# A change to a kernel

A Trainium2 kernel in raw Bass. Each change is traced through the code before it is run; then its result is given, and at the end why.

## The inputs

From the reference program:

~~~python
kernel_name = 'mk_flamingo_gated_d4_seqx_r8_b01a31'
~~~

The reference program's inputs, by name, type and shape:

~~~text
x: float32 [2, 512, 128]
ctx_768: float32 [2, 154, 96]
mask_1x1xSxS2_bk0: bool [1, 1, 512, 154]
g_xattn: float32 [4]
g_ffn: float32 [4]
L0_xattn_Wq: float32 [128, 1024]
L0_xattn_Wk: float32 [96, 1024]
L0_xattn_Wv: float32 [96, 1024]
L0_xattn_Wo: float32 [1024, 128]
L0_xattn_bo: float32 [128]
L0_ffn_weight: float32 [128, 128]
L0_ffn_bias: float32 [128]
L1_xattn_ln_gamma: float32 [128]
L1_xattn_ln_beta: float32 [128]
L1_xattn_Wq: float32 [128, 1024]
L1_xattn_Wkv: float32 [96, 2048]
L1_xattn_Wo: float32 [1024, 128]
L1_xattn_bo: float32 [128]
L1_ffn_sim_matrix: float32 [128, 16]
L1_ffn_gates: float32 [16]
L1_ffn_q_proj: float32 [16, 128, 64]
L1_ffn_k_proj: float32 [16, 128, 64]
L1_ffn_v_proj: float32 [16, 128, 64]
L1_ffn_o_proj: float32 [16, 64, 128]
L2_xattn_Wq: float32 [128, 128]
L2_xattn_Wk: float32 [128, 96]
L2_xattn_Wv: float32 [128, 96]
L2_xattn_Wo: float32 [128, 128]
L2_xattn_bo: float32 [128]
L2_ffn_shared_up: float32 [2, 64, 128]
L2_ffn_shared_down: float32 [2, 128, 64]
L2_ffn_routed_up: float32 [16, 64, 128]
L2_ffn_routed_down: float32 [16, 128, 64]
L2_ffn_router_w: float32 [16, 128]
L3_xattn_w_q: float32 [128, 128]
L3_xattn_b_q: float32 [128]
L3_xattn_w_k: float32 [96, 128]
L3_xattn_b_k: float32 [128]
L3_xattn_w_v: float32 [96, 128]
L3_xattn_b_v: float32 [128]
L3_xattn_w_o: float32 [128, 128]
L3_xattn_b_o: float32 [128]
L3_ffn_W_r: float32 [128, 128]
L3_ffn_W_k: float32 [128, 128]
L3_ffn_W_v: float32 [128, 128]
L3_ffn_mu_r: float32 [128]
L3_ffn_mu_k: float32 [128]
~~~

## The kernel

This version passes the check below. Parts that the changes do not touch are left out, as marked.

~~~python
import numpy as np
import concourse.bass as bass
from concourse import mybir
from concourse.alu_op_type import AluOpType as ALU
F32 = mybir.dt.float32
BF16 = mybir.dt.bfloat16
F16 = mybir.dt.float16
FP8 = mybir.dt.float8e4
U8 = mybir.dt.uint8
ACT = mybir.ActivationFunctionType
AX = mybir.AxisListType
P = 128
B, SEQ, C = 2, 512, 128
TILES = B * SEQ // P
TPB = SEQ // P
KEYS, KPAD = 154, 160
KREM = KPAD - P
CTX = 96
NE = 16
LN_EPS = 1e-5
LOWEST = -1e30
MASKED_ROW = 1e29
HEADS = [16, 16, 4, 16]
DIM = [64, 64, 32, 8]
UNITS = [h // 4 for h in HEADS]
UNIT0 = [TILES * sum(UNITS[:l]) for l in range(4)]
SCALE = [1.0 / float(np.sqrt(np.float32(d))) for d in DIM]
W128 = {}
W96 = {}
ROWS = {}
def _lay(table, items):
    at = 0
    for name, n in items:
        table[name] = (at, n)
        at += n
    return at
# ... lines 37 to 44 left out
GROUP_AT = [0]
for _g in W128_GROUPS:
    GROUP_AT.append(GROUP_AT[-1] + sum(n for _, n in _g))
GROUP_SHIFT = [0, 0, W128["wqT0"][0] - GROUP_AT[2], W128["wqT0"][0] + GROUP_AT[3] - GROUP_AT[2] - GROUP_AT[3]]
# ... lines 49 to 52 left out
NROWS = _lay(ROWS, [("g", 8), ("bo0", C), ("bo1", C), ("bo2", C), ("bo3", C), ("ffn_bias", C), ("gates", NE)])
def build(nc, x, w128, w96, rows, mask, cf32, cbf, out):
    def sb(name, shape, dt=F32):
        return nc.alloc_sbuf_tensor(name, shape, dt)
    sems = {}
    def sem(name):
        sems[name] = nc.alloc_semaphore(name)
        return sems[name]
    X = sb("X", [P, TILES, C])
    w128_sb = sb("w128_sb", [P, NW128_SB])
    w96_sb = sb("w96_sb", [P, NW96])
# ... lines 64 to 71 left out
    G = [sb(f"G{s}", [P, B, 16, KEYS]) for s in range(2)]
    VOM = [sb(f"VOM{s}", [P, B, 16, C]) for s in range(2)]
    VOR = [sb(f"VOR{s}", [P, B, 4, C]) for s in range(2)]
    KT = sb("KT", [P, 2, B, KPAD])
    VT = sb("VT", [P, 2, B, KPAD])
# ... lines 77 to 80 left out
    xn = sb("xn", [P, 2, C])
    xT = sb("xT", [P, 2, C])
    qT = sb("qT", [P, 2, C])
    E = sb("E", [P, 2, 4, KEYS])
    NM = sb("NM", [P, 2, 4, P])
    NR = sb("NR", [P, 2, 4, KREM])
# ... lines 87 to 90 left out
    PTM = sb("PTM", [P, 2, 4, P])
    PTR = sb("PTR", [P, 2, P])
# ... lines 93 to 98 left out
    YT = sb("YT", [P, B, 1 + SEQ])
# ... lines 100 to 113 left out
    bank = [nc.alloc_psum_tensor(f"bank{i}", [P, 512], F32) for i in range(8)]
    def w(name, n=None, off=0):
        at, size = W128[name]
        at += GROUP_SHIFT[max(i for i in range(4) if at >= GROUP_AT[i])]
        return w128_sb[:, at + off:at + off + (size if n is None else n)]
    def wc(name, n=None, off=0):
        at, size = W96[name]
        return w96_sb[0:CTX, at + off:at + off + (size if n is None else n)]
    at = W96["wk0"][0]
    ys, PC, PCT, ge = (w96_sb[:, at + i * 2 * SEQ:at + (i + 1) * 2 * SEQ].rearrange("p (s n) -> p s n", s=2) for i in range(4))
    def row(name):
        at, size = ROWS[name]
        return rows_sb[:, at:at + size]
    ident = cf_sb[:, 0:P]
    hm3 = cf_sb[:, P:P + 16]
    hm2 = cf_sb[:, P + 16:P + 20]
    identb = cb_sb[:, 0:P]
    causal = cb_sb[:, P:2 * P]
    sel1 = cb_sb[0:96, 2 * P:2 * P + NE * P].rearrange("p (e m) -> p e m", e=NE)
    sel2 = cb_sb[0:96, 2 * P + NE * P:].rearrange("p (e m) -> p e m", e=8)
    in_x, in_rows, in_c, in_mask, in_96 = (sem(n) for n in ("in_x", "in_rows", "in_c", "in_mask", "in_96"))
    in_w = [sem(f"in_w{i}") for i in range(4)]
    out_done = sem("out_done")
    names = ("setup_pool", "mask_ready", "tgh_ready", "tg_ready", "botg_ready", "w8_step", "w8_ready",
             "kv_psum", "kt_sb", "vt_sb", "g_psum", "g_sb", "vo_psum", "vom_sb", "vor_sb", "km_sb",
             "stats", "mvs", "ves", "rstds", "lnout", "xt_psum", "xt_sb", "q_psum", "q_sb",
             "scores", "rawmax", "negmax", "exps", "recips", "probs", "pt_psum", "ptm_sb", "ptr_sb", "pv", "xbias", "xupd",
             "f8", "f8b", "f8t_psum", "f8t_sb", "f0_psum", "f0_16", "f0_b",
             "y_psum", "y_sb", "sq", "sqs", "rns", "lg_psum", "gate", "gate_act", "rw_ready", "rwt_psum", "t3_step", "t3_ready",
             "r_psum", "ys_ready", "qkv_psum", "qkv_sb", "cs", "cmax", "cexp", "cnorm", "ct_psum", "ct_sb", "ca_psum", "cr", "adup_ready",
             "at_psum", "at_sb", "o_psum", "sim_sq", "sim_psum", "sim_ve", "sim_pw", "sim_ready", "sg_e", "sg_1", "sg_ready",
             "up_psum", "gelu_ready", "f3_a", "f3_b", "f3_rk", "f3_th", "f3_relu", "f3_k2", "f3_v", "f3_u")
    S = {n: sem(n) for n in names}
    def ln_index(phase, t, second=False):
        base = {"a0": 0, "f0": 8, "a1": 16, "f1": 32, "a2": 40, "f2": 48, "a3": 56, "f3": 64}[phase]
        return base + (2 * t + second if phase == "a1" else t)
    PHASES = ["a0", "f0", "a1", "f1", "a2", "f2", "a3", "f3"]
    def dve_ln_stats(dve, n, src):
        dve.bn_stats(st6[:, n % 2, :], src).then_inc(S["stats"], 1)
        dve.wait_ge(S["stats"], n + 1)
        dve.bn_aggr(mv[:, n % 2, :], st6[:, n % 2, :]).then_inc(S["mvs"], 1)
    def pool_ln(pool, n):
        pool.wait_ge(S["mvs"], n + 1)
        pool.tensor_scalar(ve[:, n % 2, :], mv[:, n % 2, 1:2], LN_EPS, 1.0, ALU.add, ALU.mult).then_inc(S["ves"], 1)
        pool.wait_ge(S["ves"], n + 1)
        pool.tensor_tensor(rstd[:, n % 2, :], ve[:, n % 2, :], half[:, :], ALU.pow).then_inc(S["rstds"], 1)
    def dve_ln_apply(dve, n, src, dst):
        dve.wait_ge(S["rstds"], n + 1)
        dve.tensor_scalar(dst, src, mv[:, n % 2, 0:1], rstd[:, n % 2, :], ALU.subtract, ALU.mult).then_inc(S["lnout"], 1)
    KV0 = [0, 8, 16, 17, 18]
    def pe_pre16(pe, l):
        g = G[l % 2]
        for blk in range(8):
            n = KV0[l] + blk
            if n >= 1:
                pe.wait_ge(S["kt_sb"], n)
                pe.wait_ge(S["vt_sb"], n)
            pe.matmul(bank[0][:, 0:B * KPAD], wc(f"wk{l}", 128, 128 * blk), wc("ctx"), start=True, stop=True)
            pe.matmul(bank[1][:, 0:B * KPAD], wc(f"wv{l}", 128, 128 * blk), wc("ctx"), start=True, stop=True).then_inc(S["kv_psum"], 1)
            pe.wait_ge(S["kt_sb"], n + 1)
            if n >= 1:
                pe.wait_ge(S["g_sb"], n)
            for j in range(2):
                r = slice(64 * j, 64 * j + 64)
                mm = pe.matmul(bank[2 + j][:, 0:B * KEYS], w(f"wqT{l}", 128, 128 * blk)[r, :], KT[r, n % 2, :, 0:KEYS],
                               start=True, stop=True)
            mm.then_inc(S["g_psum"], 1)
            pe.wait_ge(S["vt_sb"], n + 1)
            if n >= 1:
                pe.wait_ge(S["vom_sb"], n)
            if n >= 2 and blk % 2 == 0:
                pe.wait_ge(S["vor_sb"], n // 2)
            for j in range(2):
                r = slice(64 * j, 64 * j + 64)
                wo = w(f"wo{l}", 128, 128 * blk)[r, :]
                for b in range(B):
                    pe.matmul(bank[4 + 2 * j][:, b * C:(b + 1) * C], VT[r, n % 2, b, 0:P], wo, start=True, stop=True)
                    q = 32 * (2 * (blk % 2) + j)
                    mm = pe.matmul(bank[5 + 2 * j][q:q + 32, b * C:(b + 1) * C], VT[r, n % 2, b, P:KPAD], wo, start=True, stop=True)
            mm.then_inc(S["vo_psum"], 1)
    def act_pre16(act, l):
        for blk in range(8):
            n = KV0[l] + blk
            act.wait_ge(S["kv_psum"], n + 1)
            if n >= 2:
                act.wait_ge(S["g_psum"], n - 1)
            act.activation(KT[:, n % 2, :, :], bank[0][:, 0:B * KPAD].rearrange("p (b k) -> p b k", b=B), ACT.Copy, scale=SCALE[l]).then_inc(S["kt_sb"], 1)
            act.wait_ge(S["g_psum"], n + 1)
            for j in range(2):
                a = act.activation(G[l % 2][:, :, 2 * blk + j, :], bank[2 + j][:, 0:B * KEYS].rearrange("p (b k) -> p b k", b=B), ACT.Copy)
            a.then_inc(S["g_sb"], 1)
    def dve_pre16(dve, l):
        for blk in range(8):
            n = KV0[l] + blk
            dve.wait_ge(S["kv_psum"], n + 1)
            if n >= 2:
                dve.wait_ge(S["vo_psum"], n - 1)
            dve.tensor_copy(VT[:, n % 2, :, :], bank[1][:, 0:B * KPAD].rearrange("p (b k) -> p b k", b=B)).then_inc(S["vt_sb"], 1)
            dve.wait_ge(S["vo_psum"], n + 1)
            for j in range(2):
                last = dve.tensor_copy(VOM[l % 2][:, :, 2 * blk + j, :], bank[4 + 2 * j][:, 0:B * C].rearrange("p (b c) -> p b c", b=B))
            last.then_inc(S["vom_sb"], 1)
            if blk % 2:
                for h in range(4):
                    r = slice(32 * h, 32 * h + 32)
                    last = dve.tensor_copy(VOR[l % 2][r, :, blk // 2, :], bank[5 + 2 * (h % 2)][r, 0:B * C].rearrange("p (b c) -> p b c", b=B))
                last.then_inc(S["vor_sb"], 1)
    def pe_pre1(pe, l):
        n = KV0[l]
        pe.wait_ge(S["kt_sb"], n)
        pe.wait_ge(S["vt_sb"], n)
        if l == 2:
            pe.wait_ge(S["exps"], 2 + UNIT0[2])
            pe.wait_ge(S["ptm_sb"], UNIT0[2])
        pe.matmul(bank[0][:, 0:B * KPAD], wc(f"wk{l}"), wc("ctx"), start=True, stop=True)
        pe.matmul(bank[1][:, 0:B * KPAD], wc(f"wv{l}"), wc("ctx"), start=True, stop=True).then_inc(S["kv_psum"], 1)
        pe.wait_ge(S["vt_sb"], n + 1)
        pe.wait_ge(S["km_sb"], l - 1)
        for b in range(B):
            for g in range(UNITS[l]):
                k = KM0[l] + b * UNITS[l] + g
                pe.wait_ge(S["vom_sb"], 16 + k)
                pe.wait_ge(S["vor_sb"], 8 + k)
                wom = ge_wo(4 * g, 4)
                pe.matmul(bank[2][:, :], VT[:, n % 2, b, 0:P], wom, start=True, stop=True)
                for j in range(4):
                    mm = pe.matmul(bank[3][32 * j:32 * j + 32, 0:C], VT[:, n % 2, b, P:KPAD], ge_wo(4 * g + j, 1), start=True, stop=True)
                mm.then_inc(S["vo_psum"], 1)
    KM0 = [0, 0, 0, 2]
    def ge_wo(h, n):
        buf = (ys, PC, PCT, ge)[h // 4]
        return buf[:, 0, (h % 4) * C:(h % 4 + n) * C]
    def act_pre1(act, l):
        n = KV0[l]
        act.wait_ge(S["kv_psum"], n + 1)
        bias = w("bk3") if l == 3 else 0.0
        act.activation(KT[:, n % 2, :, :], bank[0][:, 0:B * KPAD].rearrange("p (b k) -> p b k", b=B), ACT.Identity,
                       bias=bias).then_inc(S["kt_sb"], 1)
    def dve_pre1(dve, l):
# ... lines 253 to 256 left out
        if l == 3:
            dve.tensor_scalar(VT[:, n % 2, :, :], vsrc, w("bv3"), None, ALU.add).then_inc(S["vt_sb"], 1)
        else:
            dve.tensor_copy(VT[:, n % 2, :, :], vsrc).then_inc(S["vt_sb"], 1)
        for g in range(UNITS[l]):
            last = dve.tensor_tensor(ge_wo(4 * g, 4).rearrange("p (h c) -> p h c", h=4),
                                     w(f"wo{l}").unsqueeze(1).to_broadcast([P, 4, C]),
                                     hm[:, 4 * g:4 * g + 4].unsqueeze(2).to_broadcast([P, 4, C]), ALU.mult)
        last.then_inc(S["km_sb"], 1)
        dve.wait_ge(S["kt_sb"], n + 1)
        for b in range(B):
            last = dve.tensor_tensor(G[l % 2][:, b, 0:HEADS[l], :],
                                     KT[:, n % 2, b, 0:KEYS].unsqueeze(1).to_broadcast([P, HEADS[l], KEYS]),
                                     hm.unsqueeze(2).to_broadcast([P, HEADS[l], KEYS]), ALU.mult)
        last.then_inc(S["g_sb"], 1)
        for b in range(B):
            for g in range(UNITS[l]):
                k = KM0[l] + b * UNITS[l] + g
                dve.wait_ge(S["vo_psum"], 16 + k + 1)
                dve.tensor_copy(VOM[l % 2][:, b, 4 * g:4 * g + 4, :], bank[2][:, :].rearrange("p (h c) -> p h c", h=4)).then_inc(S["vom_sb"], 1)
                dve.tensor_copy(VOR[l % 2][:, b, g, :], bank[3][:, 0:C]).then_inc(S["vor_sb"], 1)
    def sview(u):
        return [bank[2 * (u % 2) + i] for i in range(2)]
    def pe_scores(pe, l, t, g):
        u = UNIT0[l] + UNITS[l] * t + g
        a = TILES * l + t
        pe.wait_ge(S["exps"], u + 1)
        if g == 0:
            pe.wait_ge(S["q_sb"] if l >= 2 else S["xt_sb"], (a + 1) if l < 2 else (a - 2 * TILES + 1))
            if t == 0:
                pe.wait_ge(S["g_sb"], KV0[l + 1])
                if l == 1:
                    pe.wait_ge(S["mask_ready"], 1)
        lhs = (qT if l >= 2 else xT)[:, t % 2, :]
        for i in range(2):
            dst = sview(u)[i][:, 0:2 * KEYS]
            h = 4 * g + 2 * i
            mm = pe.matmul(dst, lhs, G[l % 2][:, t // TPB, h:h + 2, :], start=True, stop=(l != 1))
            if l == 1:
                mm = pe.matmul(dst, identb, maskb[:, t % TPB, :].unsqueeze(1).to_broadcast([P, 2, KEYS]),
                               start=False, stop=True)
        mm.then_inc(S["scores"], 1)
    def dve_max(dve, l, t, g):
        u = UNIT0[l] + UNITS[l] * t + g
        dve.wait_ge(S["scores"], u + 1)
        dve.wait_ge(S["exps"], u + 1)
        for i in range(2):
            last = dve.tensor_reduce((nmr if l == 1 else nm)[:, u % 2, 2 * i:2 * i + 2],
                                     sview(u)[i][:, 0:2 * KEYS].rearrange("p (h k) -> p h k", h=2), AX.X, ALU.max, negate=True)
        if l == 1:
            last.then_inc(S["rawmax"], 1)
            dve.wait_ge(S["rawmax"], u - UNIT0[1] + 1)
            last = dve.tensor_scalar(nm[:, u % 2, :], nmr[:, u % 2, :], MASKED_ROW, None, ALU.min)
        last.then_inc(S["negmax"], 1)
    def act_exp(act, l, t, g):
        u = UNIT0[l] + UNITS[l] * t + g
        act.wait_ge(S["negmax"], u + 1)
        if u >= 2:
            act.wait_ge(S["probs"], u - 1)
        for j in range(4):
            a = act.activation(E[:, u % 2, j, 0:KEYS], sview(u)[j // 2][:, (j % 2) * KEYS:(j % 2 + 1) * KEYS], ACT.Exp,
                               bias=nm[:, u % 2, j:j + 1], accum_out=rs[:, u % 2, j:j + 1])
        a.then_inc(S["exps"], 1)
    def dve_norm(dve, l, t, g):
        u = UNIT0[l] + UNITS[l] * t + g
        dve.wait_ge(S["exps"], u + 3)
        dve.reciprocal(rr[:, u % 2, :], rs[:, u % 2, :]).then_inc(S["recips"], 1)
        dve.wait_ge(S["recips"], u + 1)
        dve.wait_ge(S["pt_psum"], u + 1)
        r = rr[:, u % 2, :].unsqueeze(2)
        dve.tensor_tensor(NM[:, u % 2, :, :], E[:, u % 2, :, 0:P], r.to_broadcast([P, 4, P]), ALU.mult)
        dve.tensor_tensor(NR[:, u % 2, :, 0:KEYS - P], E[:, u % 2, :, P:KEYS], r.to_broadcast([P, 4, KEYS - P]), ALU.mult).then_inc(S["probs"], 1)
    def pe_turn(pe, l, t, g):
        u = UNIT0[l] + UNITS[l] * t + g
        pe.wait_ge(S["probs"], u + 1)
        pe.wait_ge(S["ptm_sb"], u + 2)
        pe.wait_ge(S["ptr_sb"], u + 2)
        for j in range(4):
            pe.transpose(bank[4][:, j * P:(j + 1) * P], NM[:, u % 2, j, :], ident)
        pe.transpose(bank[5][:, 0:P], NR[:, u % 2, :, :], ident).then_inc(S["pt_psum"], 1)
    def act_ptm(act, l, t, g):
        u = UNIT0[l] + UNITS[l] * t + g
        act.wait_ge(S["pt_psum"], u + 3)
        act.wait_ge(S["pv"], u + 1)
        act.activation(PTM[:, u % 2, :, :], bank[4][:, :].rearrange("p (j q) -> p j q", j=4), ACT.Copy).then_inc(S["ptm_sb"], 1)
    def dve_ptr(dve, l, t, g):
        u = UNIT0[l] + UNITS[l] * t + g
        dve.wait_ge(S["pt_psum"], u + 3)
        dve.wait_ge(S["pv"], u + 1)
        dve.tensor_copy(PTR[:, u % 2, :], bank[5][:, 0:P]).then_inc(S["ptr_sb"], 1)
    def pe_pv(pe, l, t, g):
        u = UNIT0[l] + UNITS[l] * t + g
        a = TILES * l + t
        if g == 0:
            pe.wait_ge(S["xupd"], XUPD[l] + t + 2)
            if t == 0:
                pe.wait_ge(S["vom_sb"], [8, 16, 18, 26][l])
                pe.wait_ge(S["vor_sb"], [4, 8, 10, 18][l])
        pe.wait_ge(S["ptm_sb"], u + 3)
        pe.wait_ge(S["ptr_sb"], u + 3)
        o = bank[7][:, 0:C]
        for j in range(4):
            pe.matmul(o, PTM[:, u % 2, j, :], VOM[l % 2][:, t // TPB, 4 * g + j, :], start=(g == 0 and j == 0), stop=False)
        pe.matmul(o, PTR[:, u % 2, :], VOR[l % 2][:, t // TPB, g, :], start=False, stop=(g == UNITS[l] - 1)).then_inc(S["pv"], 1)
    XUPD = [0, 16, 26, 36]
    XDONE = {"a0": 10, "f0": 18, "a1": 26, "f1": 28, "a2": 36, "f2": 38, "a3": 46}
    def pool_xbias(pool, l, t):
        n = ln_index(f"a{l}", t)
        pool.wait_ge(S["lnout"], n + 1)
        if l == 0 and t == 0:
            pool.wait_ge(S["botg_ready"], 4)
        pool.tensor_tensor(X[:, t, :], X[:, t, :], bo_tg[:, l, :], ALU.add).then_inc(S["xbias"], 1)
    def dve_xupd(dve, l, t):
        a = TILES * l + t
        dve.wait_ge(S["pv"], 2 + UNIT0[l] + UNITS[l] * (t + 1))
        dve.wait_ge(S["xbias"], a + 1)
        dve.scalar_tensor_tensor(X[:, t, :], bank[7][:, 0:C], tg[:, l:l + 1], X[:, t, :],
                                 ALU.mult, ALU.add).then_inc(S["xupd"], 1)
    def xready(l, t):
        if l == 0:
            return None
        if l == 1:
            return XDONE["a0"] + t + 1
        return XDONE[f"a{l - 1}"] + t // TPB + 1
    def dve_a_stats(dve, l, t):
        if xready(l, t):
            dve.wait_ge(S["xupd"], xready(l, t))
        elif t == 0:
            dve.wait_ge(in_x, 16)
        dve_ln_stats(dve, ln_index(f"a{l}", t), X[:, t, :])
    def dve_a_apply(dve, l, t):
        n = ln_index(f"a{l}", t)
        a = TILES * l + t
        dve.wait_ge(S["xt_psum"], a + 1)
        dve_ln_apply(dve, n, X[:, t, :], xn[:, t % 2, :])
        if l == 1:
            dve.wait_ge(S["lnout"], n + 1)
            dve_ln_stats(dve, n + 1, xn[:, t % 2, :])
            dve_ln_apply(dve, n + 1, xn[:, t % 2, :], xn[:, t % 2, :])
    def pool_a(pool, l, t):
        n = ln_index(f"a{l}", t)
        pool_ln(pool, n)
        if l == 1:
            pool_ln(pool, n + 1)
        pool_xbias(pool, l, t)
    def pe_xT(pe, l, t):
        n = ln_index(f"a{l}", t, second=(l == 1))
        a = TILES * l + t
        pe.wait_ge(S["lnout"], n + 1)
        if a >= 1:
            pe.wait_ge(S["xt_sb"], a)
        if a > 2 * TILES:
            pe.wait_ge(S["q_sb"], a - 2 * TILES)
        pe.transpose(bank[6][:, 0:P], xn[:, t % 2, :], ident).then_inc(S["xt_psum"], 1)
    def act_xT(act, l, t):
        a = TILES * l + t
        act.wait_ge(S["xt_psum"], a + 3)
        if l < 2:
            if a >= 2:
                act.wait_ge(S["scores"], UNIT0[l] + UNITS[l] * t - UNITS[l] if t >= 1 else UNIT0[l] - UNITS[l - 1])
        elif a - 2 * TILES >= 2:
            act.wait_ge(S["q_psum"], a - 2 * TILES - 1)
        src = bank[6][:, 0:P]
        if l == 1:
            act.activation(xT[:, t % 2, :], src, ACT.Identity, bias=w("beta"), scale=w("gamma")).then_inc(S["xt_sb"], 1)
        else:
            act.activation(xT[:, t % 2, :], src, ACT.Copy).then_inc(S["xt_sb"], 1)
    def pe_q(pe, l, t):
        pe.wait_ge(S["xt_sb"], TILES * l + t + 1)
        pe.matmul(bank[6][:, 0:P], w(f"wq{l}"), xT[:, t % 2, :], start=True, stop=True).then_inc(S["q_psum"], 1)
    def act_q(act, l, t):
        q = TILES * (l - 2) + t
        act.wait_ge(S["q_psum"], q + 1)
        if q >= 2:
            act.wait_ge(S["scores"], UNIT0[l] + UNITS[l] * (t - 1) if t >= 1 else UNIT0[l] - UNITS[l - 1])
        src = bank[6][:, 0:P]
        if l == 3:
            act.activation(qT[:, t % 2, :], src, ACT.Identity, bias=bq_s[:, :], scale=SCALE[l]).then_inc(S["q_sb"], 1)
        else:
            act.activation(qT[:, t % 2, :], src, ACT.Copy, scale=SCALE[l]).then_inc(S["q_sb"], 1)
    bq_s = sb("bq_s", [P, 1])
    def units(l):
        return [(t, g) for t in range(TILES) for g in range(UNITS[l])]
    def attention(l, eng, kind):
        us = units(l)
        n = len(us)
        per = UNITS[l]
        def prep(t, part):
            if t >= TILES:
                return
            if kind == "dve" and part == 0:
                dve_a_stats(eng, l, t)
            if kind == "pool" and part == 0:
                pool_a(eng, l, t)
            if kind == "dve" and part == 1:
                dve_a_apply(eng, l, t)
            if kind == "pe" and part == 2:
                pe_xT(eng, l, t)
            if kind == "act" and part == 2:
                act_xT(eng, l, t)
            if kind == "pe" and part == 3 and l >= 2:
                pe_q(eng, l, t)
            if kind == "act" and part == 3 and l >= 2:
                act_q(eng, l, t)
        for part in range(4):
            prep(0, part)
        for i in range(n + 3):
            if 3 <= i and kind == "dve" and us[i - 3][1] == per - 1:
                dve_xupd(eng, l, us[i - 3][0])
            if 1 <= i <= n and kind == "dve":
                dve_norm(eng, l, *us[i - 1])
            if 2 <= i <= n + 1:
                if kind == "dve":
                    dve_ptr(eng, l, *us[i - 2])
                if kind == "act":
                    act_ptm(eng, l, *us[i - 2])
            if i < n:
                t, g = us[i]
                if kind == "pe":
                    pe_scores(eng, l, t, g)
                if kind == "dve":
                    dve_max(eng, l, t, g)
                if kind == "act":
                    act_exp(eng, l, t, g)
                if per == 1:
                    for part in range(4):
                        prep(t + 1, part)
                else:
                    prep(t + 1, g)
            if 2 <= i <= n + 1 and kind == "pe":
                pe_pv(eng, l, *us[i - 2])
            if 1 <= i <= n and kind == "pe":
                pe_turn(eng, l, *us[i - 1])
    def dve_f0(dve):
        for t in range(TILES):
            n = ln_index("f0", t)
            dve.wait_ge(S["xupd"], 2 + t + 1)
            dve_ln_stats(dve, n, X[:, t, :])
            dve_ln_apply(dve, n, X[:, t, :], xn[:, t % 2, :])
            dve.wait_ge(S["lnout"], n + 1)
            dve.tensor_copy(x8[:, t % 2, :], xn[:, t % 2, :], saturate=False).then_inc(S["f8"], 1)
            dve.wait_ge(S["f8"], t + 1)
            if t >= 2:
                dve.wait_ge(S["f8t_psum"], t - 1)
            dve.tensor_copy(x8b[:, t % 2, :], x8[:, t % 2, :]).then_inc(S["f8b"], 1)
            if t >= 1:
                dve_f0_out(dve, t - 1)
        dve_f0_out(dve, TILES - 1)
    def dve_f0_out(dve, t):
        dve.wait_ge(S["f0_psum"], t + 1)
        dve.tensor_copy(u16[:, t % 2, :], bank[2 + t % 2][:, 0:C]).then_inc(S["f0_16"], 1)
        dve.wait_ge(S["f0_16"], t + 1)
        dve.tensor_tensor(ub[:, t % 2, :], u16[:, t % 2, :], row("ffn_bias"), ALU.add).then_inc(S["f0_b"], 1)
        dve.wait_ge(S["f0_b"], t + 1)
        dve.scalar_tensor_tensor(X[:, t, :], ub[:, t % 2, :], tg[:, 4:5], X[:, t, :], ALU.mult, ALU.add).then_inc(S["xupd"], 1)
    f0T = [bank[i][:, 0:64].bitcast(BF16) for i in range(2)]
    def pe_f0(pe):
        pe.wait_ge(S["w8_ready"], 1)
        pe.wait_ge(S["exps"], 2 + UNIT0[1])
        for t in range(TILES):
            pe.wait_ge(S["f8b"], t + 1)
            if t >= 2:
                pe.wait_ge(S["f8t_sb"], t - 1)
            pe.transpose(f0T[t % 2], x8b[:, t % 2, :], identb).then_inc(S["f8t_psum"], 1)
            pe.wait_ge(S["f8t_sb"], t + 1)
            if t >= 2:
                pe.wait_ge(S["f0_16"], t - 1)
            pe.matmul(bank[2 + t % 2][:, 0:C], x8T[:, t % 2, :], w8T[:, :], start=True, stop=True).then_inc(S["f0_psum"], 1)
    def act_f0(act):
        for t in range(TILES):
            act.wait_ge(S["f8t_psum"], t + 1)
            if t >= 2:
                act.wait_ge(S["f0_psum"], t - 1)
            act.activation(x8T[:, t % 2, :], f0T[t % 2], ACT.Copy).then_inc(S["f8t_sb"], 1)
    FB = {"f1": 0, "f2": 1, "f3": 2}
    def dve_y(dve, f, b):
        for i in range(TPB):
# ... lines 534 to 536 left out
            if i == 0:
                dve.wait_ge(S["xupd"], XDONE[{"f1": "a1", "f2": "a2", "f3": "a3"}[f]] - TILES + TPB * (b + 1))
            dve_ln_stats(dve, n, X[:, t, :])
            if k >= 2:
# ... lines 541 to 544 left out
    def pe_y(pe, f, b):
        for i in range(TPB):
            t = TPB * b + i
            k = TILES * FB[f] + t
            pe.wait_ge(S["lnout"], ln_index(f, t) + 1)
            if k >= 2:
                pe.wait_ge(S["y_sb"], k - 1)
            pe.transpose(bank[6 + t % 2][:, 0:P], xn[:, t % 2, :], ident).then_inc(S["y_psum"], 1)
    def act_y(act, f, b):
        for i in range(TPB):
            t = TPB * b + i
            k = TILES * FB[f] + t
            if f == "f1":
                act.wait_ge(S["lnout"], ln_index(f, t) + 1)
                if k >= 1:
                    act.wait_ge(S["sq"], k)
                act.activation(ub[:, 0, :], xn[:, t % 2, :], ACT.Square, accum_out=ss[:, b, i, :]).then_inc(S["sq"], 1)
            act.wait_ge(S["y_psum"], k + 1)
            act.activation(YT[:, b, 1 + i * P:1 + (i + 1) * P], bank[6 + t % 2][:, 0:P], ACT.Copy).then_inc(S["y_sb"], 1)
    ss = sb("ss", [P, B, TPB, 1])
    sse = sb("sse", [P, B, TPB, 1])
    rn = sb("rn", [P, B, TPB, 1])
    def pe_logits(pe, f, b, weights):
        k = TILES * FB[f] + TPB * (b + 1)
        pe.wait_ge(S["y_sb"], k)
        m = 2 * FB[f] + b
        if m >= 1:
            pe.wait_ge(S["rw_ready"], m)
        for i in range(TPB):
            mm = pe.matmul(bank[0][:, i * NE:(i + 1) * NE], YT[:, b, 1 + i * P:1 + (i + 1) * P], weights, start=True, stop=True)
        mm.then_inc(S["lg_psum"], 1)
    def pe_rwT(pe, m):
        pe.wait_ge(S["rw_ready"], m + 1)
        if m >= 1:
            pe.wait_ge(S["t3_ready"], m)
        for i in range(TPB):
            mm = pe.transpose(bank[1][0:NE, i * P:(i + 1) * P], gt[7][:, i, :], ident)
        mm.then_inc(S["rwt_psum"], 1)
    def dve_t3(dve, m, reads):
        dve.wait_ge(S["rwt_psum"], m + 1)
# ... lines 585 to 597 left out
    def pool_f1_norm(pool, b):
        pool.wait_ge(S["sq"], TPB * (b + 1))
        pool.tensor_scalar(sse[:, b, :, 0], ss[:, b, :, 0], 1e-24, 1.0, ALU.max, ALU.mult).then_inc(S["sqs"], 1)
        pool.wait_ge(S["sqs"], b + 1)
        pool.tensor_tensor(rn[:, b, :, 0], sse[:, b, :, 0], half4[:, :], ALU.pow).then_inc(S["rns"], 1)
# ... lines 603 to 605 left out
        def link(ins):
            step[0] += 1
            ins.then_inc(S["gate"], 1)
            dve.wait_ge(S["gate"], step[0])
# ... lines 610 to 635 left out
    def act_gate1(act, b):
        act.wait_ge(S["gate"], 13 * b + 3)
        act.activation(gt[1][:, :, :], gt[6][:, :, :], ACT.Exp).then_inc(S["gate_act"], 1)
    R1 = NE + 8
    def rbank(r):
        return bank[2 + r % 2]
    def pe_select(pe, r, sel, t3):
        pe.wait_ge(S["t3_ready"], t3)
        if r >= 2:
            pe.wait_ge(S["ys_ready"], r - 1)
        pe.matmul(rbank(r)[:, :], sel, T3[:, :], start=True, stop=True).then_inc(S["r_psum"], 1)
    def pe_f1_qkv(pe, b):
        r0 = R1 * b
        pe_select(pe, r0, sel1[:, 0, :], b + 1)
        for e in range(NE):
# ... lines 651 to 655 left out
            for i in range(TPB):
                mm = pe.matmul(bank[5][:, i * 64:(i + 1) * 64], y[:, i * P:(i + 1) * P], w("v", 64, 64 * e),
                               start=(e == 0 and i == 0), stop=(e == NE - 1), skip_group_check=True)
            mm.then_inc(S["qkv_psum"], 1)
    def dve_f1_ys(dve, b):
        for e in range(NE):
            r = R1 * b + e
            dve.wait_ge(S["r_psum"], r + 1)
            if NE * b + e >= 2:
                dve.wait_ge(S["qkv_psum"], NE * b + e - 1)
            dve.tensor_tensor(ys[:, e % 2, :], YT[:, b, 1:], rbank(r)[:, :], ALU.mult).then_inc(S["ys_ready"], 1)
        dve.wait_ge(S["qkv_psum"], NE * (b + 1))
        dve.tensor_scalar(q1[:, :], bank[4][0:64, :], 0.125, None, ALU.mult)
        dve.tensor_copy(k1[:, :], bank[4][64:128, :])
        dve.tensor_copy(v1[:, :, :], bank[5][:, 0:TPB * 64].rearrange("p (t d) -> p t d", t=TPB)).then_inc(S["qkv_sb"], 1)
    def pe_f1_scores(pe, b, i):
        k = TPB * b + i
        pe.wait_ge(S["qkv_sb"], b + 1)
        if k >= 1:
            pe.wait_ge(S["cexp"], k)
        pe.matmul(bank[0][:, 0:(i + 1) * P], q1[:, i * P:(i + 1) * P], k1[:, 0:(i + 1) * P], start=True, stop=False)
        pe.matmul(bank[0][:, i * P:(i + 1) * P], identb, causal, start=False, stop=True).then_inc(S["cs"], 1)
# ... lines 678 to 708 left out
    def act_f1_attn(act, b):
        for i in range(TPB):
# ... lines 711 to 717 left out
            if k >= 2:
                act.wait_ge(S["ca_psum"], k - 1)
            act.activation(PCT[:, k % 2, 0:(i + 1) * P], bank[1][:, 0:(i + 1) * P], ACT.Copy).then_inc(S["ct_sb"], 1)
            act.wait_ge(S["at_psum"], k + 1)
            act.activation(aT[:, i * P:(i + 1) * P], bank[6][:, 0:P], ACT.Copy).then_inc(S["at_sb"], 1)
    def pe_expand(pe, r0, t3, block, o_before, first_up=None):
        pass
    def pe_f1_out(pe, b):
        r0 = R1 * b + NE
        pe_select(pe, r0, sel2[:, 0, :], b + 1)
        for e in range(8):
# ... lines 729 to 731 left out
            if e == 0 and b >= 1:
                pe.wait_ge(S["xupd"], XDONE["a1"] + b)
            for i in range(TPB):
                mm = pe.matmul(bank[5][:, i * C:(i + 1) * C], ys[:, e % 2, i * P:(i + 1) * P], w("o", 128, 128 * e),
                               start=(e == 0 and i == 0), stop=(e == 7), skip_group_check=True)
            mm.then_inc(S["o_psum"], 1)
    def dve_f1_out(dve, b):
        for e in range(8):
            r = R1 * b + NE + e
            dve.wait_ge(S["r_psum"], r + 1)
            if e == 0:
                dve.wait_ge(S["at_sb"], TPB * (b + 1))
            if e >= 2:
                dve.wait_ge(S["o_psum"], 8 * b + e - 1)
            dve.tensor_tensor(ys[:, e % 2, :], aT[:, :], rbank(r)[:, :], ALU.mult).then_inc(S["ys_ready"], 1)
        dve.wait_ge(S["o_psum"], 8 * (b + 1))
        dve_xupd_batch(dve, b, 5)
    def dve_xupd_batch(dve, b, gate, src=5):
        dve.scalar_tensor_tensor(X[:, TPB * b:TPB * (b + 1), :], bank[src][:, :].rearrange("p (t c) -> p t c", t=TPB),
                                 tg[:, gate:gate + 1], X[:, TPB * b:TPB * (b + 1), :], ALU.mult, ALU.add).then_inc(S["xupd"], 1)
    def dve_gate2(dve, b):
        m = 2 + b
        step = [26 + 6 * b]
        def link(ins):
            step[0] += 1
            ins.then_inc(S["gate"], 1)
            dve.wait_ge(S["gate"], step[0])
# ... lines 759 to 771 left out
        for i in range(TPB):
            last = dve.match_replace(gt[3][:, i, :], mr[:, i, :], gt[2][:, i, :], 0.0)
        last.then_inc(S["cnorm"], 1)
        dve.wait_ge(S["cnorm"], b + 1)
        dve.tensor_tensor(gt[7][:, :, :], gt[2][:, :, :], gt[3][:, :, :], ALU.subtract).then_inc(S["rw_ready"], 1)
    def act_gate2(act, b):
        act.wait_ge(S["gate"], 26 + 6 * b + 2)
        act.activation(gt[1][:, :, :], gt[0][:, :, :], ACT.Exp).then_inc(S["gate_act"], 1)
    R2 = 2 * R1
    NUP = 9
    def pe_f2(pe, b):
        def up(k):
            n = NUP * b + k
            if n >= 2:
                pe.wait_ge(S["gelu_ready"], n - 1)
            pe.matmul(bank[6 + n % 2][:, :], w("up", 128, 128 * k), YT[:, b, 1:], start=True, stop=True).then_inc(S["up_psum"], 1)
        def down(k):
            n = NUP * b + k
# ... lines 790 to 797 left out
            for i in range(TPB):
                mm = pe.matmul(bank[5][:, i * C:(i + 1) * C], src[:, i * P:(i + 1) * P], w("down", 128, 128 * k),
                               start=(k == 0 and i == 0), stop=(k == NUP - 1), skip_group_check=True)
            mm.then_inc(S["o_psum"], 1)
        up(0)
        for k in range(NUP):
# ... lines 804 to 807 left out
    def act_f2(act, b):
        for k in range(NUP):
            n = NUP * b + k
            act.wait_ge(S["up_psum"], n + 1)
            if n >= 2:
                p = n - 2
                if p % NUP == 0:
                    act.wait_ge(S["o_psum"], 16 + p + 1)
                else:
                    act.wait_ge(S["ys_ready"], R2 + 8 * (p // NUP) + p % NUP)
            act.activation(ge[:, n % 2, :], bank[6 + n % 2][:, :], ACT.Gelu).then_inc(S["gelu_ready"], 1)
    def dve_f2(dve, b):
        for k in range(1, NUP):
            r = R2 + 8 * b + k - 1
            dve.wait_ge(S["r_psum"], r + 1)
            dve.wait_ge(S["gelu_ready"], NUP * b + k + 1)
            q = 8 * b + k - 1
            if q >= 2:
                dve.wait_ge(S["o_psum"], 16 + NUP * ((q - 2) // 8) + (q - 2) % 8 + 2)
            dve.tensor_tensor(ys[:, q % 2, :], ge[:, (NUP * b + k) % 2, :], rbank(r)[:, :], ALU.mult).then_inc(S["ys_ready"], 1)
        dve.wait_ge(S["o_psum"], 16 + NUP * (b + 1))
        dve_xupd_batch(dve, b, 6)
    omr = sb("omr", [P, 2])
    def dve_f3_mix(dve, b):
        dve.wait_ge(S["y_sb"], 2 * TILES + TPB * (b + 1))
        if b >= 1:
            dve.wait_ge(S["f3_rk"], b)
        dve.tensor_scalar(PC[:, 0, :], YT[:, b, 0:SEQ], omr[:, 0:1], None, ALU.mult)
        dve.tensor_scalar(PC[:, 1, :], YT[:, b, 0:SEQ], omr[:, 1:2], None, ALU.mult).then_inc(S["f3_a"], 1)
        dve.wait_ge(S["f3_a"], b + 1)
        dve.scalar_tensor_tensor(ys[:, 0, :], YT[:, b, 1:], w("muR"), PC[:, 0, :], ALU.mult, ALU.add)
        dve.scalar_tensor_tensor(ys[:, 1, :], YT[:, b, 1:], w("muK"), PC[:, 1, :], ALU.mult, ALU.add).then_inc(S["f3_b"], 1)
    def pe_f3(pe, b):
# ... lines 841 to 844 left out
        for i in range(TPB):
            mm = pe.matmul(bank[1][:, i * C:(i + 1) * C], ys[:, 0, i * P:(i + 1) * P], w("wr"), start=True, stop=True)
        mm.then_inc(S["f3_rk"], 1)
        pe.wait_ge(S["f3_k2"], b + 1)
        if b >= 1:
            pe.wait_ge(S["f3_u"], b)
        for i in range(TPB):
            mm = pe.matmul(bank[2][:, i * C:(i + 1) * C], ge[:, 1, i * P:(i + 1) * P], w("wv"), start=True, stop=True)
        mm.then_inc(S["f3_v"], 1)
    def act_f3(act, b):
        act.wait_ge(S["f3_rk"], b + 1)
        if b >= 1:
            act.wait_ge(S["f3_k2"], b)
        act.activation(ge[:, 0, :], bank[0][:, :], ACT.Relu)
        if b >= 1:
            act.wait_ge(S["f3_u"], b)
        act.activation(PCT[:, 0, :], bank[1][:, :], ACT.Tanh, scale=0.5).then_inc(S["f3_relu"], 1)
    def dve_f3_out(dve, b):
        dve.wait_ge(S["f3_relu"], b + 1)
        if b >= 1:
            dve.wait_ge(S["f3_v"], b)
        dve.tensor_tensor(ge[:, 1, :], ge[:, 0, :], ge[:, 0, :], ALU.mult).then_inc(S["f3_k2"], 1)
        dve.wait_ge(S["f3_v"], b + 1)
        dve.scalar_tensor_tensor(PCT[:, 1, :], PCT[:, 0, :], 1.0, bank[2][:, :], ALU.add, ALU.mult).then_inc(S["f3_u"], 1)
        dve.wait_ge(S["f3_u"], b + 1)
        dve.scalar_tensor_tensor(X[:, TPB * b:TPB * (b + 1), :], PCT[:, 1, :].rearrange("p (t c) -> p t c", t=TPB),
                                 tgh[:, :], X[:, TPB * b:TPB * (b + 1), :], ALU.mult, ALU.add).then_inc(S["xupd"], 1)
    tgh = sb("tgh", [P, 1])
    wt = [sb(f"wt{i}", [P, C]) for i in range(4)]
    wf = [sb(f"wf{i}", [P, C], FP8) for i in range(2)]
    with nc.Block() as block:
        @block.sync
        def _(sp):
            def load(i):
                at, to, shift = GROUP_AT[i], GROUP_AT[i + 1], GROUP_SHIFT[i]
                sp.dma_start(w128_sb[:, at + shift:to + shift], w128[:, at:to]).then_inc(in_w[i], 16)
            sp.dma_start(w96_sb[0:CTX, :], w96).then_inc(in_96, 16)
            load(0)
            sp.dma_start(X[:, :, :], x.rearrange("b (t p) c -> p (b t) c", p=P)).then_inc(in_x, 16)
            load(1)
            load(3)
            sp.wait_ge(S["g_psum"], 16)
            sp.wait_ge(S["vo_psum"], 16)
            load(2)
            for b in range(B):
                sp.wait_ge(S["xupd"], XDONE["a3"] + b + 1)
                sp.dma_start(out.rearrange("b (t p) c -> p (b t) c", p=P)[:, TPB * b:TPB * (b + 1), :],
                             X[:, TPB * b:TPB * (b + 1), :]).then_inc(out_done, 16)
            sp.wait_ge(out_done, 16 * B)
        @block.gpsimd
        def _(pool):
            pool.memset(half[:, :], -0.5)
            pool.memset(half4[:, :], -0.5)
            pool.memset(NR[:, :, :, :], 0.0)
# ... lines 899 to 922 left out
        def _(act):
            act.dma_start(rows_sb[:, :], rows.to_broadcast([P, NROWS])).then_inc(in_rows, 16)
            act.dma_start(cf_sb[:, :], cf32).then_inc(in_c, 16)
            act.dma_start(cb_sb[:, :], cbf.bitcast(BF16)).then_inc(in_c, 16)
            act.dma_start(mask_u8[:, :, :], mask.rearrange("(t p) k -> p t k", p=P)).then_inc(in_mask, 16)
            act.sem_inc(S["exps"], 2)
            act.sem_inc(S["ptm_sb"], 2)
            act.wait_ge(in_rows, 16)
            act.activation(tg[:, :], row("g"), ACT.Tanh).then_inc(S["tg_ready"], 1)
            act.activation(sg[:, :], row("gates"), ACT.Exp, scale=-1.0).then_inc(S["sg_e"], 1)
# ... lines 933 to 954 left out
        def _(dve):
            dve.sem_inc(S["ptr_sb"], 2)
            dve.sem_inc(S["xupd"], 2)
            dve.wait_ge(in_mask, 16)
            dve.tensor_scalar(maskb[:, :, :], mask_u8[:, :, :], -LOWEST, LOWEST, ALU.mult, ALU.add).then_inc(S["mask_ready"], 1)
            dve.wait_ge(S["tg_ready"], 1)
            for l in range(4):
                dve.tensor_scalar(bo_tg[:, l, :], row(f"bo{l}"), tg[:, l:l + 1], None, ALU.mult).then_inc(S["botg_ready"], 1)
            dve.tensor_scalar(tgh[:, :], tg[:, 7:8], 0.5, None, ALU.mult).then_inc(S["tgh_ready"], 1)
            dve.wait_ge(S["sg_e"], 1)
            dve.tensor_scalar(wt[2][:, 0:NE], sg[:, :], 1.0, None, ALU.add).then_inc(S["sg_1"], 1)
            dve.wait_ge(S["sg_1"], 1)
            dve.reciprocal(sg[:, :], wt[2][:, 0:NE]).then_inc(S["sg_ready"], 1)
            w8 = [0]
            def step(ins):
                w8[0] += 1
                ins.then_inc(S["w8_step"], 1)
                dve.wait_ge(S["w8_step"], w8[0])
            dve.wait_ge(in_w[0], 16)
            step(dve.tensor_scalar(wt[0][:, :], w("ffn0T"), 240.0, -240.0, ALU.min, ALU.max))
            step(dve.tensor_copy(wf[0][:, :], wt[0][:, :], saturate=False))
# ... lines 976 to 989 left out
            attention(1, dve, "dve")
            dve.wait_ge(in_w[2], 16)
            dve.tensor_tensor(wt[1][:, 0:NE], w("sim"), w("sim"), ALU.mult).then_inc(S["sim_sq"], 1)
            dve.memset(wt[0][:, :], 1.0).then_inc(S["sim_sq"], 1)
            dve.wait_ge(S["sim_psum"], 1)
            dve.memset(wt[3][:, 0:NE], -0.5)
            dve.tensor_scalar(wt[2][:, 0:NE], bank[0][:, 0:NE], 1e-24, None, ALU.max).then_inc(S["sim_ve"], 1)
            dve.wait_ge(S["sim_pw"], 1)
            dve.tensor_tensor(simN[:, :], simN[:, :], w("sim"), ALU.mult).then_inc(S["sim_ready"], 1)
            for b in range(B):
# ... lines 1000 to 1004 left out
                dve_f1_out(dve, b)
            dve.wait_ge(in_w[3], 16)
            dve.memset(mr[:, :, :], -1.0)
            dve.tensor_scalar(omr[:, 0:1], w("muR"), -1.0, 1.0, ALU.mult, ALU.add)
# ... lines 1009 to 1013 left out
            for b in range(B):
                dve_y(dve, "f2", b)
                dve_gate2(dve, b)
                dve_t3(dve, 2 + b, R2 + 8 * b)
                dve_f2(dve, b)
            attention(3, dve, "dve")
            for b in range(B):
                dve_y(dve, "f3", b)
                dve_f3_mix(dve, b)
                dve_f3_out(dve, b)
        @block.tensor
        def _(pe):
            pe.sem_inc(S["pt_psum"], 2)
            pe.sem_inc(S["pv"], 2)
            pe.sem_inc(S["xt_psum"], 2)
            pe.wait_ge(in_96, 16)
            pe.wait_ge(in_w[0], 16)
            pe.wait_ge(in_c, 32)
            pe_pre16(pe, 0)
            pe.wait_ge(in_w[1], 16)
            pe_pre16(pe, 1)
            attention(0, pe, "pe")
            pe_f0(pe)
            attention(1, pe, "pe")
            pe.wait_ge(S["sim_sq"], 2)
            pe.matmul(bank[0][:, 0:NE], wt[0][:, :], wt[1][:, 0:NE], start=True, stop=True).then_inc(S["sim_psum"], 1)
            pe.wait_ge(S["sim_ready"], 1)
            for b in range(B):
                pe_y(pe, "f1", b)
                pe_logits(pe, "f1", b, simN[:, :])
                pe_rwT(pe, b)
                pe_f1_qkv(pe, b)
                for i in range(TPB):
                    pe_f1_scores(pe, b, i)
                    pe_f1_rest(pe, b, i)
                pe_f1_out(pe, b)
# ... lines 1050 to 1090 left out
    w96 = np.concatenate([c96[n] for n in W96], 1)
# ... lines 1092 to 1110 left out
def kernel(**inputs):
    import concourse.bacc as bacc
    from concourse.bass_utils import run_bass_kernel_spmd
    nc = bacc.Bacc("TRN2", target_bir_lowering=False, num_devices=1)
    arrays = {k: np.ascontiguousarray(v) for k, v in layout(inputs).items()}
    args = {k: nc.dram_tensor(f"in_{k}", v.shape, mybir.dt.from_np(v.dtype), kind="ExternalInput").ap()
            for k, v in arrays.items()}
    out = nc.dram_tensor("out_x", (B, SEQ, C), F32, kind="ExternalOutput").ap()
    build(nc, out=out, **args)
    r = run_bass_kernel_spmd(nc, [{f"in_{k}": v for k, v in arrays.items()}], core_ids=[0])
    return r.results[0]["out_x"]
~~~

## The check

Each version is built for the chip and then run in the instruction-level simulator with its race detector on. The run must end, and the outputs must be finite and agree with the reference within bounds. A version can fail by a data race, a semaphore race, a deadlock, NaN or inf, wrong values, a read of memory that it has not written, or a refusal by the build. The simulator fills memory that was never written with NaN and refuses most reads of bytes that still belong to an earlier tile. The race detector takes semaphore waits and drains, with what follows from them, as order. Queue order serves between TensorE's matmuls and transposes, except in the row-tile case below; on another engine it does not order a compute instruction's write after an earlier compute instruction's read, whatever the distance. It also counts as data races, when nothing orders them, two engines on one PSUM bank and 32-partition quadrant, reads included; two matmuls from different row tiles of one tiling mode into one bank and quadrant; and two Pool instructions in which different Q7 cores both read or both write the same 16 partitions, the cores being counted from each operand's start partition. A wait on an engine's compute instruction covers its earlier compute instructions. Most reads of SBUF or PSUM bytes last written under another tensor's name are refused, padding included.

## Change 1, to the kernel above

~~~diff
--- before.py
+++ after.py
@@ -392,7 +392,9 @@
         if l == 1:
             dve.wait_ge(S["lnout"], n + 1)
             dve_ln_stats(dve, n + 1, xn[:, t % 2, :])
-            dve_ln_apply(dve, n + 1, xn[:, t % 2, :], xn[:, t % 2, :])
+    def dve_a_apply2(dve, l, t):
+        if l == 1:
+            dve_ln_apply(dve, ln_index("a1", t) + 1, xn[:, t % 2, :], xn[:, t % 2, :])
     def pool_a(pool, l, t):
         n = ln_index(f"a{l}", t)
         pool_ln(pool, n)
@@ -422,9 +424,13 @@
         else:
             act.activation(xT[:, t % 2, :], src, ACT.Copy).then_inc(S["xt_sb"], 1)
     def pe_q(pe, l, t):
+        if l < 2:
+            return
         pe.wait_ge(S["xt_sb"], TILES * l + t + 1)
         pe.matmul(bank[6][:, 0:P], w(f"wq{l}"), xT[:, t % 2, :], start=True, stop=True).then_inc(S["q_psum"], 1)
     def act_q(act, l, t):
+        if l < 2:
+            return
         q = TILES * (l - 2) + t
         act.wait_ge(S["q_psum"], q + 1)
         if q >= 2:
@@ -441,52 +447,46 @@
         us = units(l)
         n = len(us)
         per = UNITS[l]
-        def prep(t, part):
-            if t >= TILES:
-                return
-            if kind == "dve" and part == 0:
-                dve_a_stats(eng, l, t)
-            if kind == "pool" and part == 0:
-                pool_a(eng, l, t)
-            if kind == "dve" and part == 1:
-                dve_a_apply(eng, l, t)
-            if kind == "pe" and part == 2:
-                pe_xT(eng, l, t)
-            if kind == "act" and part == 2:
-                act_xT(eng, l, t)
-            if kind == "pe" and part == 3 and l >= 2:
-                pe_q(eng, l, t)
-            if kind == "act" and part == 3 and l >= 2:
-                act_q(eng, l, t)
-        for part in range(4):
-            prep(0, part)
-        for i in range(n + 3):
-            if 3 <= i and kind == "dve" and us[i - 3][1] == per - 1:
-                dve_xupd(eng, l, us[i - 3][0])
-            if 1 <= i <= n and kind == "dve":
-                dve_norm(eng, l, *us[i - 1])
-            if 2 <= i <= n + 1:
-                if kind == "dve":
-                    dve_ptr(eng, l, *us[i - 2])
-                if kind == "act":
-                    act_ptm(eng, l, *us[i - 2])
-            if i < n:
-                t, g = us[i]
-                if kind == "pe":
-                    pe_scores(eng, l, t, g)
-                if kind == "dve":
-                    dve_max(eng, l, t, g)
-                if kind == "act":
-                    act_exp(eng, l, t, g)
-                if per == 1:
-                    for part in range(4):
-                        prep(t + 1, part)
-                else:
-                    prep(t + 1, g)
-            if 2 <= i <= n + 1 and kind == "pe":
-                pe_pv(eng, l, *us[i - 2])
-            if 1 <= i <= n and kind == "pe":
-                pe_turn(eng, l, *us[i - 1])
+        def prep(i):
+            t, part = (i // 4 + 1, i % 4) if per == 4 else (None, None)
+            for p in ([part] if per == 4 else range(4)):
+                tile = t if per == 4 else i + 4 - p
+                if 0 <= tile < TILES:
+                    if kind == "dve":
+                        (dve_a_stats, dve_a_apply, dve_a_apply2, nothing)[p](eng, l, tile)
+                    if kind == "pool" and p == 0:
+                        pool_a(eng, l, tile)
+                    if kind == "pe":
+                        (nothing, nothing, pe_xT, pe_q)[p](eng, l, tile)
+                    if kind == "act":
+                        (nothing, nothing, act_xT, act_q)[p](eng, l, tile)
+        for i in range(-4, n + 4):
+            if kind != "dve":
+                prep(i)
+            if kind == "pe":
+                if 0 <= i < n:
+                    pe_scores(eng, l, *us[i])
+                if 2 <= i < n + 2:
+                    pe_turn(eng, l, *us[i - 2])
+                if 3 <= i < n + 3:
+                    pe_pv(eng, l, *us[i - 3])
+            if kind == "act":
+                if 3 <= i < n + 3:
+                    act_ptm(eng, l, *us[i - 3])
+                if 0 <= i < n:
+                    act_exp(eng, l, *us[i])
+            if kind == "dve":
+                if 4 <= i and us[i - 4][1] == per - 1:
+                    dve_xupd(eng, l, us[i - 4][0])
+                if 3 <= i < n + 3:
+                    dve_ptr(eng, l, *us[i - 3])
+                if 0 <= i < n:
+                    dve_max(eng, l, *us[i])
+                if 1 <= i < n + 1:
+                    dve_norm(eng, l, *us[i - 1])
+                prep(i)
+    def nothing(eng, l, t):
+        pass
     def dve_f0(dve):
         for t in range(TILES):
             n = ln_index("f0", t)
~~~

### Trace

1. The diff, in order.
 - `dve_a_apply` loses its last line. New `dve_a_apply2` holds it: for l == 1, the second `dve_ln_apply` in place on `xn[:, t % 2, :]`, waiting `rstds` and incrementing `lnout`.
 - `pe_q` and `act_q` return at once for l < 2 (bank 6, `qT`, `q_psum`, `q_sb` untouched there).
 - The body of `attention` is replaced. `prep(i)` now covers i from -4 and, with per == 4, does part i % 4 of tile i // 4 + 1; with per == 1, part p does tile i + 4 - p.
 - PE order per step: prep(i), scores(i), turn(i-2), pv(i-3). ACT: prep(i), ptm(i-3), exp(i). DVE: xupd(i-4), ptr(i-3), max(i), norm(i-1), prep(i). Pool: prep(i) alone.
 - `nothing` is a stub. No buffer, bank or name is added.

2. Index ranges. UNITS is [4, 4, 1, 4] and TILES is 8, so n is 32 for l = 0, 1, 3 and 8 for l = 2. With per == 4, i = -4 gives -4 // 4 + 1 = 0, part 0; i = -1 gives tile 0, part 3; i = 0..3 give tile 1; i = 28 gives tile 8, which `0 <= tile < TILES` skips. With per == 1, i = -4 gives tile 0 at part 0; i = -2 gives tile 0 at part 2. Each (tile, part) occurs once. The tails are i-3 = n-1 at i = n+2 and i-4 = n-1 at i = n+3, the last trip. Nothing is dropped.

3. Does the softmax pipeline still advance in layer 0? UNIT0[0] = 0.
 - `pe_scores` waits `exps >= u+1`; ACT starts that semaphore at 2, so exp(u-2) is needed, done in ACT step i-2.
 - `dve_max(i)` needs scores(i), from PE step i.
 - `act_exp(i)` needs max(i) and `probs >= i-1`, which is norm(i-2), placed in DVE step i-1.
 - `dve_norm(i-1)` needs exp(i-1) and `pt_psum >= i`, that is turn(i-3) from PE step i-1.
 - turn(i-2) needs norm(i-2), ptm(i-3) and ptr(i-3). The latter two wait for turn(i-3) from PE step i-1 and for pv(i-5). Both come before max(i) on DVE and exp(i) on ACT.
 - pv(i-3) needs ptm(i-3) and ptr(i-3), then at g == 0 the `xupd` of the previous tile, xupd(i-4), first on DVE in step i, whose own waits are pv(i-4) from PE step i-1 and `xbias` from Pool.
 On a middle trip, i = 13, these resolve as turn(11) after norm(11), and pv(10) after ptm(10). No cycle among these nine calls.

4. Are slots and banks kept? `E` slot u % 2 is rewritten after `probs` of u-2. `NM` and `NR` wait turn(u-2). `PTM` and `PTR` wait pv(u-2). Banks 4 and 5 are rewritten after `ptm_sb` and `ptr_sb` reach u+2, meaning both evacuations of u-1. Score banks are 2*(u % 2) and the next one; scores(u) waits exp(u-2), which itself follows max(u-2). Bank 7 is held by the `xupd` wait at g == 0. `mv` slot n % 2 is rewritten by `bn_aggr` after `dve.wait_ge(S["stats"], n + 1)`, a wait on a later DVE instruction than the apply of n-2. `rr` follows the `recips` wait of u-1. These accesses are ordered.

5. Layer 0 preparation. `pe_xT` for tile t >= 1 stands at the start of PE step 4(t-1)+2 and needs `lnout >= t+1`. The apply is part 1, at the end of DVE step 4(t-1)+1. That DVE step needs scores(4(t-1)+1), already issued by PE one step before. `act_xT` waits `xt_psum` and `scores >= 4(t-1)`, both already reachable. `pool_xbias` waits the apply. For tile 0 all parts run at i < 0, where no unit work precedes them. Layer 0 ends, and `dve_f0` and `pe_f0` have their old bodies.

6. Layer 1 preparation has a new part: where does `dve_a_apply2` fall against `pe_xT`? Both are part 2 of the same i. PE and ACT run `if kind != "dve": prep(i)` first; DVE runs `prep(i)` last, after `dve_max(eng, l, *us[i])`. Does `pe_xT` need apply2? It uses `ln_index(f"a{l}", t, second=(l == 1))`, so it waits for the second normalisation.

7. Tile 0, i = -2: `pe_xT` waits `lnout >= 16 + 1 + 1 = 18`. DVE in step -2 has no unit work, since `0 <= i` is false for max and the others are later still. apply2 raises `lnout` from 17 to 18 and PE proceeds. This first trip closes.

8. Tile 1, i = 2, by numbers. `ln_index("a1", 1, second=True)` is 16 + 2 + 1 = 19, so PE waits `lnout >= 20`. Before this, `lnout` has 8 from a0, 8 from f0, 2 from tile 0, and 1 from the first apply of tile 1 at the end of DVE step 1: 19 in all. The twentieth comes only from `dve_a_apply2(dve, 1, 1)`, in DVE's `prep(2)`.

9. What does DVE meet before that prep? In step 2, xupd, ptr are skipped (i < 3). `dve_max` for us[2] has u = UNIT0[1] + 2 = 32 + 2 = 34 and does `dve.wait_ge(S["scores"], 35)`. The scores semaphore stands at 32 from layer 0 plus units 32 and 33 of layer 1: 34. The thirty-fifth increment is `mm.then_inc(S["scores"], 1)` in `pe_scores(eng, l, *us[2])`, which PE issues after its `prep(2)`, behind the wait for `lnout >= 20`.

10. Can another increment break this? `lnout` is incremented only in `dve_ln_apply` as printed here, and `dve_y` (partly left out) comes later on DVE's own queue. `scores` is incremented only by `pe_scores` on PE. Each engine's program stops at its wait, so neither can pass. The Trainium skill describes the engines as independent instruction streams that synchronise only through semaphores, so nothing else releases either one. ACT stops too, at its `xt_psum` wait in `act_xT` for tile 1.

11. Remaining places. Layer 2 puts `pe_xT` on tile i+2 and the apply of that tile in DVE step i-1, so it has the required lead. Layer 3 has no second normalisation and resembles layer 0. The early returns in `pe_q` and `act_q` match the former `l >= 2` guard. `nothing` is defined before any call of `attention`. The left-out engine bodies do not insert anything inside `attention`.

12. Weighing. Steps 3 to 5 show no race or stall before layer 1. Steps 8 and 9 give a cycle certain on every schedule: PE waits for the second normalisation of tile 1, DVE waits for scores of unit 34 before issuing it. The forecast is a deadlock in `attention(1, ...)` at i = 2.

Verdict before the run: it deadlocks (chance of passing: 3 in 100).

### Result

The version deadlocked.

~~~text
DeadlockException: Deadlock detected!
simulate(): machine quiescent with 17 timeline(s) still parked — deadlock:
  core 0 I-176: parked on SemWait { wait: SyncWait { sync_type: semaphore, id: 127, ant_name: Some("mvs"), wait_mode: sem_ge_imm, wait_value: Some(21), wait_reg: None }, receive_overhead_ns: 35 }
  core 0 I-2672: parked on SemWait { wait: SyncWait { sync_type: semaphore, id: 135, ant_name: Some("scores"), wait_mode: sem_ge_imm, wait_value: Some(35), wait_reg: None }, receive_overhead_ns: 11 }
  core 0 I-5588: parked on SemWait { wait: SyncWait { sync_type: semaphore, id: 130, ant_name: Some("lnout"), wait_mode: sem_ge_imm, wait_value: Some(20), wait_reg: None }, receive_overhead_ns: 12 }
[cut]
~~~

## Trying a fix

Steps 8 and 9 found it: `lnout` 20 on PE, `scores` 35 on DVE. Before `dve_max`, `prep(i)` keeps the split. Same-prep order also traps layer 2: `pe_xT` of tile 1 waits `q_sb` 1 before `pe_q` of tile 0; descending parts free it.

~~~diff
--- before.py
+++ after.py
@@ -450,5 +450,5 @@
         def prep(i):
             t, part = (i // 4 + 1, i % 4) if per == 4 else (None, None)
-            for p in ([part] if per == 4 else range(4)):
+            for p in ([part] if per == 4 else (3, 2, 1, 0)):
                 tile = t if per == 4 else i + 4 - p
                 if 0 <= tile < TILES:
@@ -481,9 +481,9 @@
                 if 3 <= i < n + 3:
                     dve_ptr(eng, l, *us[i - 3])
+                prep(i)
                 if 0 <= i < n:
                     dve_max(eng, l, *us[i])
                 if 1 <= i < n + 1:
                     dve_norm(eng, l, *us[i - 1])
-                prep(i)
     def nothing(eng, l, t):
         pass
~~~

DVE reaches `dve_a_apply2` after `xupd(i-4)` and `ptr(i-3)`, which need only PE step i-1, so `lnout` 20 arrives. In layer 2, q(i+1) now precedes xT(i+2), and the `xt_sb` and `q_sb` waits alternate bank 6 correctly. The normalisation slots keep their order on DVE and Pool. Left-out callers, or a further ordering slip in the later layers that never ran, are the remaining risk; a pass is likely. Chance of passing: 90 in 100.

The patched version passed the check.

The pass confirms that both deadlocks are absent together; neither hunk was tested alone, and the patched version was not run on a chip. It cures the fault and keeps the split, but gives up running DVE's preparation behind `dve_max`, in every layer. Moving `pe_xT` and `act_xT` to part 3 for `l == 1`, idle there, could replace the second hunk; layer 2 would still need the first. "which need only PE step i-1" is false: `dve_xupd` also waits `xbias`, raised by Pool.

## Why change 1 failed

The deciding rule comes from the code: each stream stops at its wait, so a wait cannot be met by an increment that stands behind another engine's wait for something that the first engine issues only after its own wait. Before the change one `dve_a_apply` did both normalisations at part 1, and PE issued scores before its prep. A chip should hang as well (not run): the Trainium skill's page "Debugging Trainium Hangs" names unsatisfiable semaphore waits as a cause of hangs.

The trace in hindsight. Steps 8 and 9 decided it.

Step 11 is false: "Layer 2 puts `pe_xT` on tile i+2 and the apply of that tile in DVE step i-1, so it has the required lead." That lead covers `lnout` only. With `range(4)` PE runs part 2 before part 3, so at i = -1 `pe_xT` of tile 1, a = 17, waits for a `q_sb` increment whose `pe_q` PE has not yet issued. This is a second certain deadlock by the code, which no run showed, since layer 1 stops first. The patched version lacks it.

To carry over. When a software pipeline moves preparation to one side of the unit work on one engine and to the other side on another, check for each part that its producer is issued before any wait that depends on the consumer. Do this also for parts that one engine issues within the same step.
